# Stage-4 gather and scatter index staging on GpSimd: one slab copy per pass of twelve tiles

A Trainium2 kernel in raw Bass, reviewed for correctness before it was run.

## The reference

~~~python
import numpy as np
import jax
import jax.numpy as jnp
def _softmax(x, axis=-1):
    return jax.nn.softmax(x, axis=axis)
def _gelu(x):
    return jax.nn.gelu(x, approximate=True)
def _silu(x):
    return jax.nn.silu(x)
def _sigmoid(x):
    return jax.nn.sigmoid(x)
def _layernorm(x, axis=-1, eps=1e-05):
    m = jnp.mean(x, axis=axis, keepdims=True)
    v = jnp.var(x, axis=axis, keepdims=True)
    return (x - m) / jnp.sqrt(v + eps)
def _scatter_add(tgt, idx, src, axis=0):
    return tgt.at[idx].add(src)
def _segment_sum(src, seg, n):
    return jax.ops.segment_sum(src, seg, n)
kernel_name = 'mk_seq_preln_d1_jaxref_r4_345135'
def setup_inputs(seed: int=0):
    np.random.seed(seed)
    _w = jnp.asarray
    def _L0_attn_setup():
        import jax, jax.numpy as jnp
        import numpy as np
        EPS = 1e-12
        def _ln(x, g, b):
            m = x.mean(-1, keepdims=True)
            v = x.var(-1, keepdims=True)
            return (x - m) / jnp.sqrt(v + EPS) * g + b
        def _shift(x):
            return jnp.pad(x[:, :-1], ((0, 0), (1, 0), (0, 0)))
        key = jax.random.key(seed)
        ks = jax.random.split(key, 20)
        B, T, H = (4, 512, 512)
        I = 4 * H
        f32 = jnp.float32
        def gamma(k):
            return 1.0 + 0.1 * jax.random.normal(k, (H,), f32)
        def beta(k):
            return 0.1 * jax.random.normal(k, (H,), f32)
        def w(k, i, o):
            return 0.02 * jax.random.normal(k, (i, o), f32)
        return {'x': jax.random.normal(ks[0], (B, T, H), f32), 'ln1_g': gamma(ks[1]), 'ln1_b': beta(ks[2]), 'ln2_g': gamma(ks[3]), 'ln2_b': beta(ks[4]), 'tm_g': gamma(ks[5]), 'tm_b': beta(ks[6]), 'time_decay': -(0.2 + jax.random.uniform(ks[7], (H,), f32)), 'time_first': jax.random.uniform(ks[8], (H,), f32), 'Wk': w(ks[9], H, H), 'Wv': w(ks[10], H, H), 'Wr': w(ks[11], H, H), 'Wo': w(ks[12], H, H), 'bo': jnp.zeros((H,), f32), 'cm_g': gamma(ks[13]), 'cm_b': beta(ks[14]), 'Wck': w(ks[15], H, I), 'Wcv': w(ks[16], I, H), 'Wcr': w(ks[17], H, H)}
    _L0_attn_in = _L0_attn_setup()
    def _L0_ffn_setup():
        import jax, jax.numpy as jnp
        import numpy as np
        B, S, H = (2, 512, 512)
        E, I = (32, 256)
        SI = 1024
        K = 4
        G = 4
        TKG = 2
        SCALE = 2.5
        def _relu2(v):
            r = jax.nn.relu(v)
            return r * r
        key = jax.random.key(seed)
        ks = jax.random.split(key, 7)
        w = 0.02
        return {'x': jax.random.normal(ks[0], (B, S, H), jnp.float32), 'gate_w': jax.random.normal(ks[1], (H, E), jnp.float32) * w, 'e_bias': jax.random.normal(ks[2], (E,), jnp.float32) * 0.01, 'Wu': jax.random.normal(ks[3], (E, H, I), jnp.float32) * w, 'Wd': jax.random.normal(ks[4], (E, I, H), jnp.float32) * w, 'Wsu': jax.random.normal(ks[5], (H, SI), jnp.float32) * w, 'Wsd': jax.random.normal(ks[6], (SI, H), jnp.float32) * w}
    _L0_ffn_in = _L0_ffn_setup()
    _d = {'L0_attn_x': _L0_attn_in['x'], 'L0_attn_ln1_g': _L0_attn_in['ln1_g'], 'L0_attn_ln1_b': _L0_attn_in['ln1_b'], 'L0_attn_ln2_g': _L0_attn_in['ln2_g'], 'L0_attn_ln2_b': _L0_attn_in['ln2_b'], 'L0_attn_tm_g': _L0_attn_in['tm_g'], 'L0_attn_tm_b': _L0_attn_in['tm_b'], 'L0_attn_time_decay': _L0_attn_in['time_decay'], 'L0_attn_time_first': _L0_attn_in['time_first'], 'L0_attn_Wk': _L0_attn_in['Wk'], 'L0_attn_Wv': _L0_attn_in['Wv'], 'L0_attn_Wr': _L0_attn_in['Wr'], 'L0_attn_Wo': _L0_attn_in['Wo'], 'L0_attn_bo': _L0_attn_in['bo'], 'L0_attn_cm_g': _L0_attn_in['cm_g'], 'L0_attn_cm_b': _L0_attn_in['cm_b'], 'L0_attn_Wck': _L0_attn_in['Wck'], 'L0_attn_Wcv': _L0_attn_in['Wcv'], 'L0_attn_Wcr': _L0_attn_in['Wcr'], 'L0_ffn_gate_w': _L0_ffn_in['gate_w'], 'L0_ffn_e_bias': _L0_ffn_in['e_bias'], 'L0_ffn_Wu': _L0_ffn_in['Wu'], 'L0_ffn_Wd': _L0_ffn_in['Wd'], 'L0_ffn_Wsu': _L0_ffn_in['Wsu'], 'L0_ffn_Wsd': _L0_ffn_in['Wsd']}
    _x0 = _d['L0_attn_x']
    _d['L0_attn_x'] = jax.random.normal(jax.random.fold_in(jax.random.key(seed), 1), (1, 2048, 512), dtype=_x0.dtype)
    del _x0
    return _d
def reference(L0_attn_x, L0_attn_ln1_g, L0_attn_ln1_b, L0_attn_ln2_g, L0_attn_ln2_b, L0_attn_tm_g, L0_attn_tm_b, L0_attn_time_decay, L0_attn_time_first, L0_attn_Wk, L0_attn_Wv, L0_attn_Wr, L0_attn_Wo, L0_attn_bo, L0_attn_cm_g, L0_attn_cm_b, L0_attn_Wck, L0_attn_Wcv, L0_attn_Wcr, L0_ffn_gate_w, L0_ffn_e_bias, L0_ffn_Wu, L0_ffn_Wd, L0_ffn_Wsu, L0_ffn_Wsd):
    def _L0_attn_ref(x, ln1_g, ln1_b, ln2_g, ln2_b, tm_g, tm_b, time_decay, time_first, Wk, Wv, Wr, Wo, bo, cm_g, cm_b, Wck, Wcv, Wcr):
        import jax, jax.numpy as jnp
        import numpy as np
        EPS = 1e-12
        def _ln(x, g, b):
            m = x.mean(-1, keepdims=True)
            v = x.var(-1, keepdims=True)
            return (x - m) / jnp.sqrt(v + EPS) * g + b
        def _shift(x):
            return jnp.pad(x[:, :-1], ((0, 0), (1, 0), (0, 0)))
        B, T, H = x.shape
        x1 = _ln(x, ln1_g, ln1_b)
        xln = _ln(x1, tm_g, tm_b)
        xs = _shift(xln)
        mix = xln * time_first + xs * (1.0 - time_first)
        v = xln @ Wv
        r = jax.nn.sigmoid(mix @ Wr)
        dec = jnp.exp(time_decay[None, :] * (T - 1 - jnp.arange(T))[:, None])
        vmix = jnp.einsum('bth,th->bh', v, dec)[:, None, :]
        time_out = r * (vmix @ Wo + bo)
        x2 = x + time_out
        xc = _ln(_ln(x2, ln2_g, ln2_b), cm_g, cm_b)
        xcs = _shift(xc)
        kc = jnp.square(jax.nn.relu(xcs @ Wck))
        vc = kc @ Wcv
        rc = jax.nn.sigmoid(xc @ Wcr)
        return x2 + rc * vc
    def _L0_ffn_ref(x, gate_w, e_bias, Wu, Wd, Wsu, Wsd):
        import jax, jax.numpy as jnp
        import numpy as np
        B, S, H = (2, 512, 512)
        E, I = (32, 256)
        SI = 1024
        K = 4
        G = 4
        TKG = 2
        SCALE = 2.5
        def _relu2(v):
            r = jax.nn.relu(v)
            return r * r
        orig_shape = x.shape
        h = x.reshape(-1, H)
        T = h.shape[0]
        logits = h @ gate_w
        scores = jax.nn.sigmoid(logits)
        sfc = scores + e_bias[None, :]
        per_group = sfc.reshape(T, G, E // G)
        group_scores = jnp.sum(jax.lax.top_k(per_group, 2)[0], axis=-1)
        _, gidx = jax.lax.top_k(group_scores, TKG)
        group_mask = jnp.sum(jax.nn.one_hot(gidx, G, dtype=sfc.dtype), axis=1)
        score_mask = jnp.repeat(group_mask, E // G, axis=-1)
        sfc_masked = jnp.where(score_mask > 0, sfc, 0.0)
        _, topk_idx = jax.lax.top_k(sfc_masked, K)
        topk_w = jnp.take_along_axis(scores, topk_idx, axis=1)
        topk_w = topk_w / (jnp.sum(topk_w, axis=-1, keepdims=True) + 1e-20)
        topk_w = topk_w * SCALE
        combine = jnp.zeros((T, E), scores.dtype).at[jnp.arange(T)[:, None], topk_idx].add(topk_w)
        up = jnp.einsum('th,ehi->tei', h, Wu)
        act = _relu2(up)
        routed = jnp.einsum('tei,te,eih->th', act, combine, Wd)
        shared = _relu2(h @ Wsu) @ Wsd
        out = (routed + shared).reshape(orig_shape)
        return out
    x = L0_attn_x
    x = x + _L0_attn_ref(_layernorm(x, axis=-1), L0_attn_ln1_g, L0_attn_ln1_b, L0_attn_ln2_g, L0_attn_ln2_b, L0_attn_tm_g, L0_attn_tm_b, L0_attn_time_decay, L0_attn_time_first, L0_attn_Wk, L0_attn_Wv, L0_attn_Wr, L0_attn_Wo, L0_attn_bo, L0_attn_cm_g, L0_attn_cm_b, L0_attn_Wck, L0_attn_Wcv, L0_attn_Wcr)
    x = x + _L0_ffn_ref(_layernorm(x, axis=-1), L0_ffn_gate_w, L0_ffn_e_bias, L0_ffn_Wu, L0_ffn_Wd, L0_ffn_Wsu, L0_ffn_Wsd)
    return x
_drawn_inputs = setup_inputs
def setup_inputs(seed=0):
    import zlib
    import numpy as np
    out = dict(_drawn_inputs(seed))
    spreads = {'L0_attn_bo': (0.0, 0.296)}
    factors = {'L0_attn_ln1_g': 6.438,
     'L0_attn_ln1_b': 4.013,
     'L0_attn_ln2_g': 6.96,
     'L0_attn_ln2_b': 7.138,
     'L0_attn_tm_g': 6.871,
     'L0_attn_tm_b': 3.463,
     'L0_attn_time_decay': 2.994,
     'L0_attn_time_first': 7.429,
     'L0_attn_Wr': 4.038,
     'L0_attn_cm_g': 6.785,
     'L0_attn_cm_b': 7.145,
     'L0_attn_Wcr': 4.062,
     'L0_ffn_e_bias': 25.789,
     'L0_ffn_gate_w': 4.668,
     'L0_ffn_Wu': 4.704,
     'L0_ffn_Wd': 4.264,
     'L0_ffn_Wsu': 2.911}
    for name, (base, spread) in spreads.items():
        noise = np.random.default_rng([zlib.crc32(name.encode()), seed]).standard_normal(out[name].shape)
        drawn = base * np.exp(spread * noise) if base else spread * noise
        out[name] = jnp.asarray(drawn.astype(out[name].dtype))
    for name, factor in factors.items():
        out[name] = (out[name] * factor).astype(out[name].dtype)
    return out
~~~

## The kernel before

This version passed the check below.

Parts that the change does not touch are left out, as marked.

~~~python
import concourse.bass as bass
from concourse import mybir
from contextlib import ExitStack
F = mybir.dt.float32
R = mybir.dt.float32r
HALF = mybir.dt.float16
I32 = mybir.dt.int32
U32 = mybir.dt.uint32
ALU = mybir.AluOpType
ACT = mybir.ActivationFunctionType
AX = mybir.AxisListType.X
P = 128
T, H = 2048, 512
NT = T // P
BT = 4
NB = NT // BT
BLK = BT * P
C = H // P
CI = 2048
NCI = CI // P
SI = 1024
NSI = SI // P
E, EI, TOPK, GROUPS = 32, 256, 4, 4
ROUTE_SCALE = 2.5
EPS_OUT, EPS_IN = 1e-5, 1e-12
SLOT_TILES = T * TOPK // P + E
GROUP = 12
GROUP_MUL, GROUP_SHIFT = (1 << 17) // GROUP + 1, 17
PACK = 6
OWNER_BITS = 5
assert E == 1 << OWNER_BITS and SLOT_TILES % GROUP == 0 and GROUP % 4 == 0
assert all(n * GROUP_MUL >> GROUP_SHIFT == n // GROUP and n * GROUP_MUL < 1 << 24 for n in range(SLOT_TILES))
KB = 1024
# ... lines 34 to 46 left out
def program(nc, a, out, scratch):
    ctx = ExitStack()
    sem_names = {}
    def sem(name):
        if name not in sem_names:
            sem_names[name] = ctx.enter_context(nc.semaphore(name))
# ... lines 53 to 55 left out
    with ctx:
        z_d = scratch("z_d", [T, H])
        wcv_d = scratch("wcv_d", [NCI, P, 2 * H])
        xp_d = scratch("xp_d", [T, H])
        h_d = scratch("h_d", [T, H])
        hT_d = scratch("hT_d", [NB, P, 2, C, BLK])
        z_rows, xp_rows, h_rows = (m.rearrange("(b j p) d -> b p j d", j=BT, p=P) for m in (z_d, xp_d, h_d))
        base_d = scratch("base_d", [T, H])
        y_d = scratch("y_d", [T * TOPK + 2 * P, H])
        y_rows = y_d[0:T * TOPK].rearrange("(n p k) d -> n p (k d)", p=P, k=TOPK)
        base_rows = base_d.rearrange("(b j p) d -> b p j d", j=BT, p=P)
        ident = at("ident", [P, P], F, 200.5)
        onesq = at("onesq", [P, P], F, 201)
        sbc = at("sbc", [P, H], F, 201.5)
        tf = at("tf", [P, C], F, 203.5)
        omtf = at("omtf", [P, C], F, 203.53125)
        ages = at("ages", [P, NT], F, 203.5625)
        mean0 = at("mean0", [P, NT], F, 203.625)
        rstd0 = at("rstd0", [P, NT], F, 203.6875)
        zrow = at("zrow", [P, H], HALF, 203.75)
        nsc = at("nsc", [P, 16, BT], F, 204.75)
        nsci = at("nsci", [P, 2, BT], I32, 205)
        bns = at("bns", [P, BT, 6], F, 205.0625)
        bna = at("bna", [P, BT, 2], F, 205.1875)
        tri = at("tri", [P, P], F, 205.25)
        wck = [at(f"wck_{s}", [P, C, CI], R, 32 * n) for n, s in enumerate(("hi", "lo"))]
        wcr = [at(f"wcr_{s}", [P, C, H], R, 64 + 8 * n) for n, s in enumerate(("hi", "lo"))]
        g1b = at("g1b", [P, 4, H], F, 80)
        tdb = at("tdb", [P, H], F, 88)
        bob = at("bob", [P, H], F, 205.75)
        xb = at("xb", [P, BT, H], F, 92)
        x1 = at("x1", [P, BT, H], F, 100)
        xln = at("xln", [P, BT, H], F, 108)
        dec = at("dec", [P, BT, H], F, 116)
        xlnT = at("xlnT", [P, C, BLK + 1], F, 124)
        mx = at("mx", [P, C, BLK], F, 132.25)
        mixT = [at(f"mixT_{s}", [P, C, BLK], R, 140.25 + 8 * n) for n, s in enumerate(("hi", "lo"))]
        zo = at("zo", [P, 2, H], F, 156.25)
        wr = [at(f"wr_{s}", [P, C, H], R, 160.25 + 8 * n) for n, s in enumerate(("hi", "lo"))]
        raw = at("raw", [P, C * H], F, 176.25)
        stage = at("stage", [P, C, 2, H], R, 184.25)
        wv = at("wv", [P, C, H], F, 80)
        wo = at("wo", [P, C, H], F, 88)
        pv = at("pv", [P, C, H], F, 128)
        vmb = at("vmb", [P, C, P], F, 136)
        vm = at("vm", [P, C], F, 138)
        vring = at("vring", [P, 4, 2 * H], R, 80)
        g2b = at("g2b", [P, 4, H], F, 96)
        f1 = at("f1", [P, 2, BT, H], F, 104)
        f2 = at("f2", [P, BT, H], F, 120)
        hb = at("hb", [P, BT, H], F, 128)
        xcT = [at(f"xcT_{s}", [P, C, BLK + 1], R, 136 + 8.0625 * n) for n, s in enumerate(("hi", "lo"))]
        rc = at("rc", [P, BT, H], F, 152.5)
        ra = at("ra", [P, 2, BLK], F, 160.5)
        ksp = [at(f"ksp_{s}", [P, 2, BLK], R, 164.5 + 4 * n) for n, s in enumerate(("hi", "lo"))]
        hT = [at(f"hT_{c}", [P, 2, BLK], R, kb) for c, kb in enumerate((172.5, 176.5, 196, 186))]
        gw = [at(f"gw_{s}", [P, C, E], R, 180.5 + 0.5 * n) for n, s in enumerate(("hi", "lo"))]
        gwf = at("gwf", [P, C, E], F, 181.5)
        sgT = at("sgT", [E, BLK], F, 182)
        tmp = at("tmp", [P, BT, H], F, 186)
        scores = at("scores", [P, NT, E], F, 194)
        wsu = [at(f"wsu_{s}", [P, C, SI], R, 16 * n) for n, s in enumerate(("hi", "lo"))]
        wsd = [at(f"wsd_{s}", [P, NSI, H], R, 32 + 16 * n) for n, s in enumerate(("hi", "lo"))]
        hTb = at("hTb", [P, 2, 2, C, BLK], R, 64)
        xps = at("xps", [P, BT, H], F, 104)
        so = at("so", [P, BT, H], F, 112)
        raw3 = [at("raw3a", [P, 2, C * 2 * P], F, 120), at("raw3b", [P, 2, C * 2 * P], F, 96)]
        big = [at(f"big{n}", [P, NT, E], F, kb) for n, kb in enumerate((186, 188, 190, 192, 196, 198))]
        cmp4 = at("cmp4", [P, E, E], F, 186)
        hot_p = at("hot_p", [P, 2, NT, P], HALF, 172.5)
        hot_q = at("hot_q", [P, 2, NT, SLOT_TILES], HALF, 152.5)
        iota_p = at("iota_p", [P, P], F, 180.5)
        iota_q = at("iota_q", [P, SLOT_TILES], F, 181)
        token = at("token", [P, NT], F, 181.375)
        four = at("four", [P, NT], F, 181.4375)
        before = at("before", [P, GROUPS, GROUPS], F, 181.5)
        top8 = at("top8", [P, NT, 8], F, 181.5625)
        ebias = at("ebias", [P, E], F, 182.0625)
        small = at("small", [P, 8, NT * GROUPS], F, 182.1875)
        smi = at("smi", [P, 2, NT * GROUPS], I32, 184.1875)
        slot_i = at("slot_i", [P, TOPK, NT], I32, 184.6875)
        share = at("share", [P, TOPK, NT], F, 184.9375)
        ends_i = at("ends_i", [P, E], I32, 185.1875)
        owner_i = at("owner_i", [P, SLOT_TILES], I32, 185.3125)
        passes_i = at("passes_i", [P, 2], I32, 185.6875)
        ids = at("ids", [P, SLOT_TILES], I32, 206.0)
        rows_i = at("rows_i", [P, SLOT_TILES], I32, 206.5)
        spare = at("spare", [P, SLOT_TILES], F, 207)
        hot_f = [at(f"hot_f{k}", [P, NT, SLOT_TILES], HALF, kb) for k, kb in enumerate((100.5, 96))]
        wu4 = at("wu4", [P, 4, C * EI], F, 120)
        wd4 = at("wd4", [P, 4, EI // P * H], F, 136)
        xg = [at(f"xg{n}", [P, H], F, kb) for n, kb in enumerate((96, 98, 18, 20))]
        xT4 = at("xT4", [P, 2, C * P], F, 0)
        a4 = at("a4", [P, 2, EI], F, 8)
        aT4 = at("aT4", [P, 2, 2, EI], R, 10)
        yo = at("yo", [P, 2, H], F, 14)
        wds = at("wds", [P, 2, 2, EI // P * H], R, 34)
        idc = at("idc", [P, 4], I32, 100.0)
        idy = at("idy", [P, 2], I32, 100.125)
        yg = at("yg", [P, 4, TOPK * H], F, 104)
        acc = at("acc", [P, NT, H], F, 64)
        bank = [ctx.enter_context(nc.psum_tensor(f"bank{i}", [P, 512], F)) for i in range(8)]
        block = ctx.enter_context(nc.Block())
        RSQRT_STEPS = 3 + 9
        def rsqrt(dve, st, v, y):
            half, t = nsci[:, 0], nsc[:, 15]
            st.do(nc.vector.tensor_scalar(half, v.bitcast(I32), 1, None, ALU.logical_shift_right))
            st.sync()
            st.do(nc.vector.tensor_scalar(nsci[:, 1], half, -1.0, float(0x5F3759DF), ALU.mult, ALU.add))
            st.sync()
            st.do(nc.vector.tensor_copy(y, nsci[:, 1].bitcast(F)))
            for _ in range(3):
                st.sync()
                st.do(nc.vector.scalar_tensor_tensor(out=t, in0=y, scalar=-0.5, in1=y, op0=ALU.mult, op1=ALU.mult))
                st.sync()
                st.do(nc.vector.tensor_tensor(t, t, v, ALU.mult))
                st.sync()
                st.do(nc.vector.scalar_tensor_tensor(out=y, in0=t, scalar=1.5, in1=y, op0=ALU.add, op1=ALU.mult))
            st.sync()
        STATS_STEPS = 2 * BT + 1
        NORM_A = STATS_STEPS + 2 * RSQRT_STEPS + 6
        NORM_B = STATS_STEPS + RSQRT_STEPS + 3 * BT - 1
        S1 = NORM_A + NORM_B
        def stats(dve, st, src, eps):
            for j in range(BT):
                st.do(nc.vector.bn_stats(bns[:, j], src[:, j]))
            st.sync(apart=True)
            for j in range(BT):
                st.do(nc.vector.bn_aggr(bna[:, j], bns[:, j]))
            st.sync()
            st.do(nc.vector.tensor_scalar(nsc[:, 1], bna[:, :, 1], eps, None, ALU.add))
            st.sync()
        def dve_norms_a(dve, b):
            st = Steps(dve, sem("s1_dve"), b * S1)
            dve.wait_ge(sem("x_in"), 16 * b + 16)
            stats(dve, st, xb, EPS_OUT)
            rsqrt(dve, st, nsc[:, 1], nsc[:, 2])
            mean_b, rstd_b = mean0[:, bass.ds(b * BT, BT)], rstd0[:, bass.ds(b * BT, BT)]
            st.do(nc.vector.tensor_scalar(mean_b, bna[:, :, 0], 1.0, None, ALU.mult))
            st.do(nc.vector.tensor_scalar(rstd_b, nsc[:, 2], 1.0, None, ALU.mult))
            st.do(nc.vector.tensor_tensor(nsc[:, 3], nsc[:, 2], nsc[:, 2], ALU.mult))
            st.sync()
            st.do(nc.vector.tensor_tensor(nsc[:, 3], nsc[:, 3], bna[:, :, 1], ALU.mult))
            st.sync()
            st.do(nc.vector.tensor_scalar(nsc[:, 3], nsc[:, 3], EPS_IN, None, ALU.add))
            st.sync()
            rsqrt(dve, st, nsc[:, 3], nsc[:, 4])
            st.do(nc.vector.tensor_tensor(nsc[:, 4], nsc[:, 4], nsc[:, 2], ALU.mult))
            st.sync()
            assert st.k == NORM_A, (st.k, NORM_A)
        def dve_norms_b(dve, b):
            st = Steps(dve, sem("s1_dve"), b * S1 + NORM_A)
            for j in range(BT):
                i = nc.vector.scalar_tensor_tensor(out=x1[:, j], in0=xb[:, j], scalar=bna[:, j, 0:1],
                                                   in1=g1b[:, 0], op0=ALU.subtract, op1=ALU.mult)
                i.then_inc(sem("x_free"), 1) if j == BT - 1 else st.do(i)
            dve.wait_ge(sem("x_free"), b + 2)
            for j in range(BT):
                st.do(nc.vector.scalar_tensor_tensor(out=x1[:, j], in0=x1[:, j], scalar=nsc[:, 4, j:j + 1],
                                                     in1=g1b[:, 1], op0=ALU.mult, op1=ALU.add))
            st.sync()
            stats(dve, st, x1, EPS_IN)
            rsqrt(dve, st, nsc[:, 1], nsc[:, 2])
            for j in range(BT):
                st.do(nc.vector.scalar_tensor_tensor(out=x1[:, j], in0=x1[:, j], scalar=bna[:, j, 0:1],
                                                     in1=g1b[:, 2], op0=ALU.subtract, op1=ALU.mult))
            st.sync()
            dve.wait_ge(sem("m_done"), b + 1)
            for j in range(BT):
                nc.vector.scalar_tensor_tensor(out=xln[:, j], in0=x1[:, j], scalar=nsc[:, 2, j:j + 1],
                                               in1=g1b[:, 3], op0=ALU.mult, op1=ALU.add).then_inc(sem("xln_in"), 1)
            dve.wait_ge(sem("xln_in"), b * BT + BT)
            assert st.k == NORM_B, (st.k, NORM_B)
        def dve_mix(dve, b):
            for c in range(C):
                dve.wait_ge(sem("xt_in"), b * C + c + 3)
                nc.vector.scalar_tensor_tensor(out=mx[:, c], in0=xlnT[:, c, 0:BLK], scalar=omtf[:, c:c + 1],
                                               in1=mx[:, c], op0=ALU.mult, op1=ALU.add).then_inc(sem("mix_in"), 1)
            dve.wait_ge(sem("mix_in"), b * C + C)
            nc.vector.tensor_scalar(xlnT[:, :, 0:1], xlnT[:, :, BLK:BLK + 1], 1.0, None,
                                    ALU.mult).then_inc(sem("xt_free"), 1)
        def stage1_vector(dve):
            nc.vector.memset(xlnT[:, :, 0:1], 0.0).then_inc(sem("carry0"), 1)
            dve_norms_a(dve, 0)
            dve.wait_ge(sem("par_in"), 16 * 7)
            dve.wait_ge(sem("cst"), 5)
            nc.vector.tensor_scalar(omtf[:], tf[:], -1.0, 1.0, ALU.mult, ALU.add).then_inc(sem("omtf"), 1)
            dve.wait_ge(sem("omtf"), 1)
            dve.wait_ge(sem("carry0"), 1)
            dve_norms_b(dve, 0)
            with dve.Fori(1, NB) as b:
                dve_norms_a(dve, b)
                dve_mix(dve, b - 1)
                dve_norms_b(dve, b)
# ... lines 250 to 315 left out
        def stage1_gpsimd(pool):
            nc.gpsimd.memset(ident[:], 0.0).then_inc(sem("cst"), 1)
            nc.gpsimd.memset(onesq[:], 1.0).then_inc(sem("cst"), 1)
            nc.gpsimd.memset(zrow[:], 0.0).then_inc(sem("cst"), 1)
            pool.wait_ge(sem("cst"), 3)
            nc.gpsimd.affine_select(out=ident[:], in_=ident[:], compare_op=ALU.not_equal, fill=1.0, base=0,
                                    pattern=[[-1, P]], channel_multiplier=1).then_inc(sem("cst"), 1)
            nc.gpsimd.affine_select(out=tri[:], in_=onesq[:], compare_op=ALU.is_gt, fill=0.0, base=0,
                                    pattern=[[1, P]], channel_multiplier=-1).then_inc(sem("cst"), 1)
            nc.gpsimd.iota(ages[:], [[-P, NT]], base=T - 1, channel_multiplier=-1,
                           allow_small_or_imprecise_dtypes=True).then_inc(sem("ages_in"), 1)
            pool.sem_inc(sem("mixlo_in"), 4)
            pool.wait_ge(sem("whi"), 1)
            nc.gpsimd.tensor_tensor(wr[1][:].rearrange("p c n -> p (c n)"), raw[:],
                                    wr[0][:].rearrange("p c n -> p (c n)"), ALU.subtract).then_inc(sem("wlo"), 1)
            with pool.Fori(0, NB) as b:
                wait_apart(pool, sem("whi"), 2 * b + 2)
                nc.gpsimd.tensor_tensor(wck[1][:, bass.ds(b, 1)].rearrange("p a n -> p (a n)"), raw[:],
                                        wck[0][:, bass.ds(b, 1)].rearrange("p a n -> p (a n)"),
                                        ALU.subtract).then_inc(sem("wlo"), 1)
                for c in range(C):
                    pool.wait_ge(sem("mixhi_in"), b * C + c + 1)
                    nc.gpsimd.tensor_tensor(mixT[1][:, c], mx[:, c], mixT[0][:, c],
                                            ALU.subtract).then_inc(sem("mixlo_in"), 1)
                pool.wait_ge(sem("whi"), 2 * b + 3)
                nc.gpsimd.tensor_tensor(stage[:, :, 1], raw[:].rearrange("p (c n) -> p c n", c=C),
                                        stage[:, :, 0], ALU.subtract).then_inc(sem("wlo"), 1)
            pool.wait_ge(sem("whi"), 2 * NB + 2)
            nc.gpsimd.tensor_tensor(wcr[1][:].rearrange("p c n -> p (c n)"), raw[:],
                                    wcr[0][:].rearrange("p c n -> p (c n)"), ALU.subtract).then_inc(sem("wlo"), 1)
        def pe_block1(pe, b, last=False):
# ... lines 347 to 385 left out
        def stage1_tensor(pe):
            pe.sem_inc(sem("m_done"), 1)
            pe.wait_ge(sem("cst"), 5)
            for c in range(C):
# ... lines 390 to 407 left out
        def stage1_sync(sp):
# ... lines 409 to 416 left out
            for name, credit in (("x_free", 1), ("xt_free", 1), ("xt_in", 2), ("z_free", 2), ("zo_st0", 16),
                                 ("zo_st1", 16), ("wst", 16)):
                sp.sem_inc(sem(name), credit)
            sp.wait_ge(sem("wlo"), 1)
            sp.dma_start(raw[:], wck_rows[0]).then_inc(sem("raw_in"), 16)
# ... lines 422 to 468 left out
        TH_AT = 3
        FRONT, TAIL = 4 * BT + 2 * (STATS_STEPS + RSQRT_STEPS) + 3 * BT, STATS_STEPS + RSQRT_STEPS
# ... lines 471 to 628 left out
        def pool_inner(pool, n, i):
            pool.wait_ge(sem("khi_in"), n + 1)
            nc.gpsimd.tensor_tensor(ksp[1][:, i % 2], ra[:, i % 2], ksp[0][:, i % 2],
                                    ALU.subtract).then_inc(sem("klo_in"), 1)
        def stage2_gpsimd(pool):
# ... lines 634 to 761 left out
        def stage2_sync(sp):
            for name, credit in (("u_in", 4), ("h_st", 16), ("kc_free", 2), ("klo_in", 2), ("vc_done", 2),
                                 ("loTH_in", 8), ("ht_st", 16),
                                 ("bs_st", 16), ("xt4", 2), ("u4", 2), ("r4", 2), ("at4", 2), ("al4", 2),
                                 ("d4", 2), ("y4", 2)):
                sp.sem_inc(sem(name), credit)
            sp.wait_ge(sem("wlo"), 2 * NB + 2)
            sp.dma_start(gwf[:], square("L0_ffn_gate_w")).then_inc(sem("gwf_in"), 16)
# ... lines 770 to 778 left out
        BETWEEN_AT = 2
# ... lines 780 to 854 left out
        def pool_numbers(pool):
            pool.wait_ge(sem("sc_in"), NB)
            nc.gpsimd.iota(iota_p[:], [[1, P]], base=0, channel_multiplier=0, allow_small_or_imprecise_dtypes=True)
            nc.gpsimd.iota(iota_q[:], [[1, SLOT_TILES]], base=0, channel_multiplier=0, allow_small_or_imprecise_dtypes=True)
            nc.gpsimd.iota(token[:], [[P, NT]], base=0, channel_multiplier=1, allow_small_or_imprecise_dtypes=True)
            nc.gpsimd.iota(four[:], [[TOPK, NT]], base=0, channel_multiplier=0, allow_small_or_imprecise_dtypes=True)
            nc.gpsimd.iota(spare[:], [[0, SLOT_TILES // 2], [P, 2]], base=T * TOPK + 1, channel_multiplier=1,
                           allow_small_or_imprecise_dtypes=True)
            nc.gpsimd.memset(before[:], 1.0).then_inc(sem("num_in"), 1)
            pool.wait_ge(sem("num_in"), 1)
            nc.gpsimd.affine_select(out=before[:], in_=before[:], compare_op=ALU.is_gt, fill=0.0, base=0,
                                    pattern=[[1, GROUPS], [-1, GROUPS]], channel_multiplier=0).then_inc(sem("num_in"), 1)
        def pool_block3(pool, b, first=False, last=False):
            for i in range(NSI):
                pool_inner(pool, N3 + b * NSI + i, i)
                if first and i < 4:
                    lo3(pool, nc.gpsimd, ORDER3[4 + i])
                if first and i == TH_AT + 2:
                    pool_numbers(pool)
# ... lines 874 to 876 left out
            for j in range(BT):
                pool.wait_ge(sem("sh_in"), b * BT + j + 1)
                nc.gpsimd.tensor_tensor(so[:, j], so[:, j], xps[:, j], ALU.add).then_inc(sem("bs_in"), 1)
        def stage3_gpsimd(pool):
            pool_block3(pool, 0, first=True)
# ... lines 882 to 901 left out
        def landed(sp, r, s):
            wait_apart(sp, sem(f"w4_in{s}"), 32 * r + 32)
            sp.sem_inc(sem("win"), 1)
        def first_experts(sp):
            sp.wait_ge(sem("wsu_lo1"), 2)
# ... lines 907 to 946 left out
        def routing_vector(dve):
# ... lines 948 to 1048 left out
            for k in range(TOPK):
                if k >= 2:
                    dve.wait_ge(sem("ids_mm"), k - 1)
                col = lambda m: m[:, k * NT:(k + 1) * NT]
                st.do(v.tensor_tensor(hot_p[:, k % 2], iota_p[:].unsqueeze(1).to_broadcast([P, NT, P]),
                                      col(r).unsqueeze(2).to_broadcast([P, NT, P]), ALU.is_equal))
                shape_q = [P, NT, SLOT_TILES]
                run(v.tensor_tensor(hot_f[k % 2][:], iota_q[:].unsqueeze(1).to_broadcast(shape_q),
                                    col(q).unsqueeze(2).to_broadcast(shape_q), ALU.is_equal))
                v.tensor_tensor(hot_q[:, k % 2], hot_f[k % 2][:], token[:].unsqueeze(2).to_broadcast(shape_q),
                                ALU.mult).then_inc(sem("hot_in"), 1)
# ... lines 1060 to 1065 left out
            run(v.tensor_scalar(owner, owner, float(E - 1), None, ALU.min))
            single = small[:, 6:8].rearrange("p a b -> p (a b)")[:, 0:SLOT_TILES].bitcast(I32)
            shifted = smi[:].rearrange("p a b -> p (a b)")[:, 0:SLOT_TILES]
            run(v.tensor_copy(single, owner))
# ... lines 1070 to 1080 left out
            dve.wait_ge(sem("ids_mm"), TOPK)
            v.tensor_copy(ids[:], bank[6][:, 0:SLOT_TILES]).then_inc(sem("ids_in"), 1)
            choice, other_row = (small[:, n:n + 2].rearrange("p a b -> p (a b)")[:, 0:SLOT_TILES] for n in (0, 2))
            run(v.tensor_copy(choice, bank[7][:, 0:SLOT_TILES]))
# ... lines 1085 to 1090 left out
            run(v.scalar_tensor_tensor(out=choice, in0=choice, scalar=-1.0, in1=other_row, op0=ALU.add, op1=ALU.add))
            v.tensor_copy(rows_i[:], choice).then_inc(sem("rows_in"), 1)
        N4 = N3 + NB * NSI
        def passes_of(engine):
            return engine.value_load(passes_i[0:1, 0:1], min_val=E // GROUP - 1, max_val=PASSES - 1)
        PASSES = SLOT_TILES // GROUP
# ... lines 1097 to 1106 left out
        def stage4_tensor(pe):
            def tin(g, u, s):
                pe.wait_ge(sem(f"xg_in{s}"), (g - s) * 4 + 16)
                pe.wait_ge(sem("xt4"), g + 1)
                for c in range(C):
# ... lines 1112 to 1137 left out
                turn(g, u)
            pe.wait_ge(sem("sh_in"), NB * BT)
            pe.wait_ge(sem("owner_in"), 1)
            passes = passes_of(pe)
            tin(0, 0, 0)
            up(0, 0, first_owners(pe, 1)[0])
            tin(1, 1, 1)
            turn(0, 0)
            with pe.Fori(0, PASSES - 1) as i, pe.If(i < passes):
                for k, e in owners(pe, GROUP * i + 1):
                    step(GROUP * i + 1 + k, (1 + k) % 2, e, (2 + k) % 4)
            rest = GROUP * passes
            last = rest + GROUP - 1
            for k, e in owners(pe, rest + 1, GROUP - 1):
                if k < GROUP - 2:
                    step(rest + 1 + k, (1 + k) % 2, e, (2 + k) % 4)
            up(last, 1, e)
            down(last - 1, 0)
            turn(last, 1)
            down(last, 1)
        def stage4_scalar(act):
            def x_in(g, u):
                act.wait_ge(sem("t4"), g + 1)
                act.wait_ge(sem("u4"), g + 1)
                nc.scalar.activation(xT4[:, u], bank[u][:], ACT.Copy).then_inc(sem("xt4"), 1)
            def relu(g, u):
                act.wait_ge(sem("u4"), g + 3)
                act.wait_ge(sem("at4"), g + 1)
                nc.scalar.activation(a4[:, u], bank[2 + u][:, 0:EI], ACT.Relu).then_inc(sem("r4"), 1)
            def a_hi(g, u):
                act.wait_ge(sem("at4"), g + 3)
                act.wait_ge(sem("d4"), g + 1)
                nc.scalar.activation(aT4[:, u, 0], bank[4 + u][:, 0:EI], ACT.Copy).then_inc(sem("ah4"), 1)
            def w_hi(g, u, e):
                act.wait_ge(sem("d4"), g + 1)
                wait_apart(act, sem("win"), e + 1)
                nc.scalar.activation(wds[:, u, 0], slot_of(wd4, e), ACT.Copy).then_inc(sem("wh4"), 1)
            def take_y(g, u, first=False):
                act.wait_ge(sem("d4"), g + 3)
                if not first:
                    act.wait_ge(sem(f"y_st{u}"), (g - u) * 8)
                nc.scalar.activation(yo[:, u], bank[6 + u][:], ACT.Copy).then_inc(sem("y4"), 1)
            def step(g, u, e, more=True, first=False):
                a_hi(g - 1, 1 - u)
                w_hi(g, u, e)
                relu(g, u)
                if more:
                    x_in(g + 1, 1 - u)
                take_y(g - 1, 1 - u, first)
            act.wait_ge(sem("vc_done"), 2 + N4)
            act.wait_ge(sem("owner_in"), 1)
            passes = passes_of(act)
            e0, e1, e2 = first_owners(act, 3)
            w_hi(0, 0, e0)
            x_in(0, 0)
            relu(0, 0)
            x_in(1, 1)
            step(1, 1, e1, first=True)
            step(2, 0, e2, first=True)
            with act.Fori(0, PASSES - 1) as i, act.If(i < passes):
                for k, e in owners(act, GROUP * i + 3):
                    step(GROUP * i + 3 + k, (1 + k) % 2, e)
            rest = GROUP * passes
            last = rest + GROUP - 1
            for k, e in owners(act, rest + 3, GROUP - 3):
                step(rest + 3 + k, (1 + k) % 2, e, more=k < GROUP - 4)
            a_hi(last, 1)
            take_y(last, 1)
        def stage4_vector(dve):
            def square4(g, u):
                dve.wait_ge(sem("r4"), g + 3)
                nc.vector.tensor_tensor(a4[:, u], a4[:, u], a4[:, u], ALU.mult).then_inc(sem("s4"), 1)
            def a_lo(g, u):
                dve.wait_ge(sem("ah4"), g + 1)
                nc.vector.tensor_tensor(aT4[:, u, 1], bank[4 + u][:, 0:EI], aT4[:, u, 0],
                                        ALU.subtract).then_inc(sem("al4"), 1)
            def w_lo(g, u, e):
                dve.wait_ge(sem("wh4"), g + 1)
                nc.vector.tensor_tensor(wds[:, u, 1], slot_of(wd4, e), wds[:, u, 0], ALU.subtract).then_inc(sem("wl4"), 1)
            def step(g, u, e):
                a_lo(g - 1, 1 - u)
                square4(g, u)
                w_lo(g, u, e)
            dve.wait_ge(sem("owner_in"), 1)
            passes = passes_of(dve)
            w_lo(0, 0, first_owners(dve, 1)[0])
            square4(0, 0)
            with dve.Fori(0, PASSES - 1) as i, dve.If(i < passes):
                for k, e in owners(dve, GROUP * i + 1):
                    step(GROUP * i + 1 + k, (1 + k) % 2, e)
            rest = GROUP * passes
            last = rest + GROUP - 1
            for k, e in owners(dve, rest + 1, GROUP - 1):
                step(rest + 1 + k, (1 + k) % 2, e)
            a_lo(last, 1)
        def gather(pool, g, s):
            nc.gpsimd.tensor_copy(idc[:, s:s + 1], ids[:, bass.ds(g, 1)]).then_inc(sem("idc_in"), 1)
            wait_apart(pool, sem("idc_in"), g + 1)
            pool.indirect_dma_start(out=xg[s][:], out_offset=None, in_=h_d,
                                    in_offset=bass.IndirectOffsetOnAxis(ap=idc[:, s:s + 1].bitcast(U32), axis=0)
                                    ).then_inc(sem(f"xg_in{s}"), 16)
        def first_gathers(pool):
            pool.wait_ge(sem("ids_in"), 1)
            pool.wait_ge(sem("h_st"), 16 * NB + 16)
            gather(pool, 0, 0)
            gather(pool, 1, 1)
        def stage4_gpsimd(pool):
            def scatter(g, u):
                wait_apart(pool, sem("y4"), g + 3)
                nc.gpsimd.tensor_copy(idy[:, u:u + 1], rows_i[:, bass.ds(g, 1)]).then_inc(sem("idy_in"), 1)
                wait_apart(pool, sem("idy_in"), g + 1)
                pool.indirect_dma_start(out=y_d, out_offset=bass.IndirectOffsetOnAxis(ap=idy[:, u:u + 1].bitcast(U32), axis=0),
                                        in_=yo[:, u], in_offset=None).then_inc(sem(f"y_st{u}"), 16)
            def fetch(g, s):
                wait_apart(pool, sem("t4"), g - 3)
                gather(pool, g, s)
            pool.wait_ge(sem("owner_in"), 1)
            pool.wait_ge(sem("rows_in"), 1)
            passes = passes_of(pool)
            pool.wait_ge(sem("vc_done"), 2 + N4)
            gather(pool, 2, 2)
            gather(pool, 3, 3)
            with pool.Fori(0, PASSES - 1) as i, pool.If(i < passes):
                for k in range(GROUP):
                    fetch(GROUP * i + k + 4, k % 4)
                    scatter(GROUP * i + k, k % 2)
            rest = GROUP * passes
            for k in range(GROUP):
                if k < GROUP - 4:
                    fetch(rest + k + 4, k % 4)
                scatter(rest + k, k % 2)
        def stage4_sync(sp):
            base_load(sp)
            sp.wait_ge(sem("owner_in"), 1)
            with sp.Fori(1, E // 4) as r:
                for s in range(4):
                    end = sp.value_load(ends_i[0:1, bass.ds(4 * r + s - 4, 1)], min_val=1, max_val=SLOT_TILES)
                    wait_apart(sp, sem("d4"), end + 2)
                    load(sp, 4 * r + s, s)
                    landed(sp, r if s else r - 1, (s - 1) % 4)
            landed(sp, E // 4 - 1, 3)
        YRING = 4
        def base_load(sp):
            sp.wait_ge(sem("bs_st"), 16 * NB + 16)
            sp.wait_ge(sem("kc_in"), N4)
            for b in range(NB):
                sp.dma_start(acc[:, b * BT:(b + 1) * BT], base_rows[b]).then_inc(sem("acc_in"), 16)
        def stage5_sync(sp):
            sp.wait_ge(sem("owner_in"), 1)
            passes = passes_of(sp)
            for u in range(2):
                wait_apart(sp, sem(f"y_st{u}"), 8 * GROUP * passes + 8 * GROUP)
            def fetch(n, u):
                sp.dma_start(yg[:, u], y_rows[bass.ds(n, 1)].rearrange("a p m -> (a p) m")).then_inc(sem(f"yg_in{u}"), 16)
            for u in range(YRING):
                fetch(u, u)
            with sp.Fori(1, NT // YRING) as i:
                for u in range(YRING):
                    wait_apart(sp, sem("o5"), TOPK * (YRING * i + u - u % 2 - YRING + 2))
                    fetch(YRING * i + u, u)
        def stage5_vector(dve):
            dve.wait_ge(sem("acc_in"), 16 * NB)
            with dve.Fori(0, NT // YRING) as i:
                for pair in range(0, YRING, 2):
                    first = TOPK * (YRING * i + pair)
                    for u in (pair, pair + 1):
                        wait_apart(dve, sem(f"yg_in{u}"), 16 * i + 16)
                    for k in range(TOPK):
                        for u in (pair, pair + 1):
                            if k:
                                wait_apart(dve, sem("o5"), first + 2 * k + u - pair - 1)
                            row = acc[:, bass.ds(YRING * i + u, 1)].rearrange("p a d -> p (a d)")
                            nc.vector.scalar_tensor_tensor(out=row, in0=yg[:, u, k * H:(k + 1) * H],
                                                           scalar=share[:, k, bass.ds(YRING * i + u, 1)], in1=row,
                                                           op0=ALU.mult, op1=ALU.add).then_inc(sem("o5"), 1)
        def stage5_scalar(act):
            pair_rows = out[0].rearrange("(n t p) d -> n p t d", t=2, p=P)
            with act.Fori(0, NT // 2) as n:
                wait_apart(act, sem("o5"), 2 * TOPK * n + 2 * TOPK)
                act.dma_start(pair_rows[bass.ds(n, 1)].rearrange("a p t d -> p (a t) d"),
                              acc[:, bass.ds(2 * n, 2)]).then_inc(sem("o_st"), 16)
            act.wait_ge(sem("o_st"), 16 * (NT // 2))
        @block.sync
        def _(sp):
            stage1_sync(sp)
            stage2_sync(sp)
            stage3_sync(sp)
            stage4_sync(sp)
            stage5_sync(sp)
        @block.gpsimd
        def _(pool):
            stage1_gpsimd(pool)
            stage2_gpsimd(pool)
            stage3_gpsimd(pool)
            stage4_gpsimd(pool)
        @block.scalar
        def _(act):
            stage1_scalar(act)
            stage2_scalar(act)
            stage3_scalar(act)
            stage4_scalar(act)
            stage5_scalar(act)
        @block.vector
        def _(dve):
            front = stage1_vector(dve)
            stage2_vector(dve, front)
            routing_vector(dve)
            stage4_vector(dve)
            stage5_vector(dve)
        @block.tensor
        def _(pe):
            stage1_tensor(pe)
            stage2_tensor(pe)
            stage3_tensor(pe)
            stage4_tensor(pe)
def kernel(**inputs):
    import numpy as _np
    import concourse.bacc as _bacc
    from concourse import mybir as _mybir
    from concourse.bass_utils import run_bass_kernel_spmd as _run
    nc = _bacc.Bacc("TRN2", target_bir_lowering=False, num_devices=1)
    arrays, args = {}, {}
    for name, value in inputs.items():
        v = _np.ascontiguousarray(value)
        arrays[f"in_{name}"] = v
        args[name] = nc.dram_tensor(f"in_{name}", v.shape, _mybir.dt.from_np(v.dtype), kind="ExternalInput").ap()
    out = nc.dram_tensor("out", (1, T, H), _mybir.dt.float32, kind="ExternalOutput").ap()
    program(nc, args, out, lambda name, shape: nc.dram_tensor(name, shape, F).ap())
# ... lines 1366 to 1368 left out
~~~

## The change

In the expert stage every gather and every scatter used to copy one column of row numbers into a small fixed-address tile and wait for that copy. The new version copies a whole pass of row numbers at once: twelve columns of `ids` into `idc` and twelve of `rows_i` into `idy`. Each indirect DMA then takes its offsets from a static column. Four extra columns of `idc` serve the first four gathers. The old slab is released by gather completions on one side, and on the other by a new engine-side semaphore, `y_given`, which the scatters raise.

~~~diff
--- before.py
+++ after.py
@@ -149,10 +149,10 @@
         a4 = at("a4", [P, 2, EI], F, 8)
         aT4 = at("aT4", [P, 2, 2, EI], R, 10)
         yo = at("yo", [P, 2, H], F, 14)
         wds = at("wds", [P, 2, 2, EI // P * H], R, 34)
-        idc = at("idc", [P, 4], I32, 100.0)
-        idy = at("idy", [P, 2], I32, 100.125)
+        idc = at("idc", [P, GROUP + 4], I32, 100.0)
+        idy = at("idy", [P, GROUP], I32, 100.125)
         yg = at("yg", [P, 4, TOPK * H], F, 104)
         acc = at("acc", [P, NT, H], F, 64)
         bank = [ctx.enter_context(nc.psum_tensor(f"bank{i}", [P, 512], F)) for i in range(8)]
         block = ctx.enter_context(nc.Block())
@@ -1229,44 +1229,58 @@
             last = rest + GROUP - 1
             for k, e in owners(dve, rest + 1, GROUP - 1):
                 step(rest + 1 + k, (1 + k) % 2, e)
             a_lo(last, 1)
-        def gather(pool, g, s):
-            nc.gpsimd.tensor_copy(idc[:, s:s + 1], ids[:, bass.ds(g, 1)]).then_inc(sem("idc_in"), 1)
-            wait_apart(pool, sem("idc_in"), g + 1)
+        def gather(pool, s, col):
             pool.indirect_dma_start(out=xg[s][:], out_offset=None, in_=h_d,
-                                    in_offset=bass.IndirectOffsetOnAxis(ap=idc[:, s:s + 1].bitcast(U32), axis=0)
+                                    in_offset=bass.IndirectOffsetOnAxis(ap=idc[:, col:col + 1].bitcast(U32), axis=0)
                                     ).then_inc(sem(f"xg_in{s}"), 16)
         def first_gathers(pool):
             pool.wait_ge(sem("ids_in"), 1)
+            nc.gpsimd.tensor_copy(idc[:, GROUP:GROUP + 4], ids[:, 0:4]).then_inc(sem("idc_in"), 1)
+            wait_apart(pool, sem("idc_in"), 1)
             pool.wait_ge(sem("h_st"), 16 * NB + 16)
-            gather(pool, 0, 0)
-            gather(pool, 1, 1)
+            gather(pool, 0, GROUP)
+            gather(pool, 1, GROUP + 1)
         def stage4_gpsimd(pool):
-            def scatter(g, u):
+            def scatter(g, k):
                 wait_apart(pool, sem("y4"), g + 3)
-                nc.gpsimd.tensor_copy(idy[:, u:u + 1], rows_i[:, bass.ds(g, 1)]).then_inc(sem("idy_in"), 1)
-                wait_apart(pool, sem("idy_in"), g + 1)
-                pool.indirect_dma_start(out=y_d, out_offset=bass.IndirectOffsetOnAxis(ap=idy[:, u:u + 1].bitcast(U32), axis=0),
-                                        in_=yo[:, u], in_offset=None).then_inc(sem(f"y_st{u}"), 16)
-            def fetch(g, s):
+                u = k % 2
+                pool.indirect_dma_start(out=y_d, out_offset=bass.IndirectOffsetOnAxis(ap=idy[:, k:k + 1].bitcast(U32), axis=0),
+                                        in_=yo[:, u], in_offset=None, engine_sem=sem("y_given")).then_inc(sem(f"y_st{u}"), 16)
+            def fetch(g, k):
                 wait_apart(pool, sem("t4"), g - 3)
-                gather(pool, g, s)
+                gather(pool, k % 4, k)
+            def fetch_slab(i, n):
+                for s in range(4):
+                    wait_apart(pool, sem(f"xg_in{s}"), 16 * (GROUP // 4) * i + 16)
+                nc.gpsimd.tensor_copy(idc[:, 0:n], ids[:, bass.ds(GROUP * i + 4, n)]).then_inc(sem("idc_in"), 1)
+                wait_apart(pool, sem("idc_in"), i + 2)
+            def scatter_slab(i):
+                wait_apart(pool, sem("y_given"), GROUP * i + 1)
+                nc.gpsimd.tensor_copy(idy[:], rows_i[:, bass.ds(GROUP * i, GROUP)]).then_inc(sem("idy_in"), 1)
+                wait_apart(pool, sem("idy_in"), i + 1)
+            pool.sem_inc(sem("y_given"), 1)
             pool.wait_ge(sem("owner_in"), 1)
             pool.wait_ge(sem("rows_in"), 1)
             passes = passes_of(pool)
             pool.wait_ge(sem("vc_done"), 2 + N4)
-            gather(pool, 2, 2)
-            gather(pool, 3, 3)
+            gather(pool, 2, GROUP + 2)
+            gather(pool, 3, GROUP + 3)
             with pool.Fori(0, PASSES - 1) as i, pool.If(i < passes):
+                fetch_slab(i, GROUP)
                 for k in range(GROUP):
-                    fetch(GROUP * i + k + 4, k % 4)
-                    scatter(GROUP * i + k, k % 2)
-            rest = GROUP * passes
+                    fetch(GROUP * i + k + 4, k)
+                    if k == 0:
+                        scatter_slab(i)
+                    scatter(GROUP * i + k, k)
+            fetch_slab(passes, GROUP - 4)
             for k in range(GROUP):
                 if k < GROUP - 4:
-                    fetch(rest + k + 4, k % 4)
-                scatter(rest + k, k % 2)
+                    fetch(GROUP * passes + k + 4, k)
+                if k == 0:
+                    scatter_slab(passes)
+                scatter(GROUP * passes + k, k)
         def stage4_sync(sp):
             base_load(sp)
             sp.wait_ge(sem("owner_in"), 1)
             with sp.Fori(1, E // 4) as r:
~~~

## The check

The check is the build for the chip, then a run in the instruction-level simulator with its race detector on. The run must end, and the outputs must be finite and agree with the reference within bounds. The ways it can end:

A. it passes
B. a data race: two accesses to the same memory (SBUF, PSUM or DRAM) that nothing orders, a PSUM bank conflict among them
C. a semaphore race: a wait that different increments can meet, or an increment or clear that is not ordered with a wait and can change what the wait sees
D. deadlock or hang: instructions wait on each other for ever, whether the build finds the cycle, the simulator stops, or the run times out
E. NaN or inf turns up in an output or on the way
F. wrong values: finite, but they differ from the reference by more than the check allows
G. a read of memory that was never written or still holds another tile's data, or an access out of bounds
H. the build refuses the kernel: no space, an operand or instruction that the hardware rules do not allow, or a check of the builder such as low-precision accumulation
I. the chip stops the program with an error

## The review, before the run

**Reuse of `idy` (least trust).** `scatter_slab(i)` overwrites all twelve columns while scatters 12i-2 and 12i-1 may still be in flight. `take_y` guarantees only that scatter g-2 has landed before tile g's output is ready, so y_st does not cover it. The guard is `wait_apart(pool, sem("y_given"), GROUP * i + 1)`, raised through `engine_sem=sem("y_given")`.
- The count is exact if the increment is 1 per scatter: one credit plus 12i scatters gives 12i+1, so the wait needs every earlier one. For i = 0, 1, 7 that is 1, 13, 85.
- The credit comes from the Pool's own `sem_inc`, ahead of the wait in program order.
- The Trainium skill's DMA page says Q7 cores compute SWDGE descriptors. Offsets are therefore consumed at generation, and an engine-side signal is the right event to wait for.
- Two things are not proved by visible code: that the builder takes this argument beside `then_inc`, and that the detector ties the offset read to this signal rather than to DMA completion.

**Reuse of `idc`.** Before `fetch_slab(i)`, each slot s has had 1 + 3i gathers, so xg_in{s} tops out at 48i+16. The wait is `16 * (GROUP // 4) * i + 16`, the same number. All readers of columns 0–11 have finished. Columns 12–15 are written once, and gathers 2 and 3 read them later. Safe.

**Copy-to-DMA order.** `idc_in` is 1 after `first_gathers` and i+2 after `fetch_slab(i)`. `idy_in` is i+1 after `scatter_slab(i)`. The waits are 1, `i + 2` and `i + 1`, all exact. The Trainium skill's GPSIMD page requires such a wait between Pool instructions that cross cores, and it is kept.

**Indices.** Fetch k of slab i uses column k = `ids[12i+4+k]` and slot k%4, which equals (12i+k+4)%4. Scatter k uses `rows_i[12i+k]` and u = k%2, the parity of g because GROUP is even. In the loop i ≤ 6, so the `ids` slice ends at 88. In the tail `passes` ≤ 7, so the slices end at 84+4+8 = 96 and 84+12 = 96. Both fit SLOT_TILES = 96. The tail copies eight columns and fetches eight.

**Trip counts.** The loop runs slabs 0 to passes-1 and the tail runs slab `passes`. Each u gets 6(passes+1) scatters, so y_st{u} ends at 96(passes+1), which is what `stage5_sync` waits for.

**Deadlock.** `fetch_slab` waits only for gathers already issued, and `scatter_slab` only for scatters already issued. Neither needs a later consumer. The t4 and y4 waits keep their values and order.

**Data buffers.** `xg` is still guarded by `wait_apart(pool, sem("t4"), g - 3)`. `yo` is still guarded by y4 and y_st. The two alternating spare-row blocks of `y_d` are still ordered: scatter g waits for y4, and `take_y(g)` waited for scatter g-2.

**Layout.** `idc` takes 64 bytes at 100.0 KB and ends at 100.0625. `idy` takes 48 bytes at 100.125 and ends near 100.172. `hot_f0` starts at 100.5, `xg1` ends at 100, and `hot_f1` ends at 99. Both tiles lie in the second half of `raw3b`, as before, and the first write still comes behind `ids_in`. The wider tiles touch no new neighbour.

**Uninitialised reads and dtypes.** `ids` and `rows_i` are filled across all 96 columns before `ids_in` and `rows_in`. `first_gathers` waits for the former and `stage4_gpsimd` for the latter. The copies are int32 to int32 with small values, as before. Offset operands remain [P, 1].

**Semaphore races.** Every new wait equals the total issued so far, so no subset of increments can meet it early. Later increments are issued behind it by the same engine.

Chances: A 0.68, B 0.11, C 0.05, D 0.03, E 0.01, F 0.02, G 0.01, H 0.08, I 0.01.

Forecast: A.

## The result

The version failed with a data race.

~~~text
RaceCondition: Single-core race (core 0)
WRITE(idy_158) without proper synchronization with prior op READ(idy_158) that updates y_st1 to 96, but this WRITE only waited on y_st1 >= 80.
Prior Instruction I-1418 :  PL DMACopy out=[dt.float32@y_d_set:[[512, 8448], [1, 512]]] in=[dt.float32@yo_155_set+512:[[1024, 128], [1, 512]], dt.uint32@idy_158_set+11:[[12, 128], [1, 1]], R[Pool_last_index_1416]] queue=qPoolDynamic mode=Copy oob_is_err=True cce_op=AluOpType.bypass single_packet=False ant_dge_precooked=False  update:S[y_st1]+=16 update:S[y_given]++1
Current Instruction I-1271 :  PL TensorCopy out=[dt.int32@idy_158_set:[[12, 128], [1, 12]]] in=[dt.int32@rows_i_142_set:R[Pool_tmp_1274][[96, 128], [1, 12]]]  update:S[idy_in]++1
~~~

## The repair

A later version passed the same check. Against the failing version:

~~~diff
--- before.py
+++ after.py
@@ -1224,67 +1224,76 @@
             square4(0, 0)
             with dve.Fori(0, PASSES - 1) as i, dve.If(i < passes):
                 for k, e in owners(dve, GROUP * i + 1):
                     step(GROUP * i + 1 + k, (1 + k) % 2, e)
             rest = GROUP * passes
             last = rest + GROUP - 1
             for k, e in owners(dve, rest + 1, GROUP - 1):
                 step(rest + 1 + k, (1 + k) % 2, e)
             a_lo(last, 1)
-        def gather(pool, s, col):
-            pool.indirect_dma_start(out=xg[s][:], out_offset=None, in_=h_d,
+        HALF_PASS = GROUP // 2
+        def gather(pool, k, col):
+            pool.indirect_dma_start(out=xg[k % 4][:], out_offset=None, in_=h_d,
                                     in_offset=bass.IndirectOffsetOnAxis(ap=idc[:, col:col + 1].bitcast(U32), axis=0)
-                                    ).then_inc(sem(f"xg_in{s}"), 16)
+                                    ).then_inc(sem(f"xg_in{k % 4}"), 16)
         def first_gathers(pool):
             pool.wait_ge(sem("ids_in"), 1)
             nc.gpsimd.tensor_copy(idc[:, GROUP:GROUP + 4], ids[:, 0:4]).then_inc(sem("idc_in"), 1)
-            wait_apart(pool, sem("idc_in"), 1)
+            nc.gpsimd.tensor_copy(idc[:, 0:HALF_PASS], ids[:, 4:4 + HALF_PASS]).then_inc(sem("idc_in"), 1)
+            wait_apart(pool, sem("idc_in"), 2)
             pool.wait_ge(sem("h_st"), 16 * NB + 16)
             gather(pool, 0, GROUP)
             gather(pool, 1, GROUP + 1)
         def stage4_gpsimd(pool):
             def scatter(g, k):
                 wait_apart(pool, sem("y4"), g + 3)
-                u = k % 2
                 pool.indirect_dma_start(out=y_d, out_offset=bass.IndirectOffsetOnAxis(ap=idy[:, k:k + 1].bitcast(U32), axis=0),
-                                        in_=yo[:, u], in_offset=None, engine_sem=sem("y_given")).then_inc(sem(f"y_st{u}"), 16)
+                                        in_=yo[:, k % 2], in_offset=None).then_inc(sem(f"y_st{k % 2}"), 16)
             def fetch(g, k):
                 wait_apart(pool, sem("t4"), g - 3)
-                gather(pool, k % 4, k)
-            def fetch_slab(i, n):
-                for s in range(4):
-                    wait_apart(pool, sem(f"xg_in{s}"), 16 * (GROUP // 4) * i + 16)
-                nc.gpsimd.tensor_copy(idc[:, 0:n], ids[:, bass.ds(GROUP * i + 4, n)]).then_inc(sem("idc_in"), 1)
-                wait_apart(pool, sem("idc_in"), i + 2)
-            def scatter_slab(i):
-                wait_apart(pool, sem("y_given"), GROUP * i + 1)
-                nc.gpsimd.tensor_copy(idy[:], rows_i[:, bass.ds(GROUP * i, GROUP)]).then_inc(sem("idy_in"), 1)
-                wait_apart(pool, sem("idy_in"), i + 1)
-            pool.sem_inc(sem("y_given"), 1)
+                gather(pool, k, k)
+            def slab(tile, of, name, at, n, first, counted):
+                nc.gpsimd.tensor_copy(tile[:, at:at + n], of[:, bass.ds(first, n)]).then_inc(sem(name), 1)
+                wait_apart(pool, sem(name), counted)
+            def second_half(i, n):
+                for k in range(4):
+                    wait_apart(pool, sem(f"xg_in{k}"), 4 * GROUP * i + 16)
+                slab(idc, ids, "idc_in", HALF_PASS, n, GROUP * i + 4 + HALF_PASS, 2 * i + 3)
+                for u in range(2):
+                    wait_apart(pool, sem(f"y_st{u}"), 8 * GROUP * i + 16)
+                slab(idy, rows_i, "idy_in", HALF_PASS, HALF_PASS, GROUP * i + HALF_PASS, 2 * i + 2)
+            def next_first_half(i):
+                for k in range(4):
+                    wait_apart(pool, sem(f"xg_in{k}"), 4 * GROUP * i + (48 if k < 2 else 32))
+                slab(idc, ids, "idc_in", 0, HALF_PASS, GROUP * i + GROUP + 4, 2 * i + 4)
+                for u in range(2):
+                    wait_apart(pool, sem(f"y_st{u}"), 8 * GROUP * i + 48)
+                slab(idy, rows_i, "idy_in", 0, HALF_PASS, GROUP * i + GROUP, 2 * i + 3)
             pool.wait_ge(sem("owner_in"), 1)
             pool.wait_ge(sem("rows_in"), 1)
             passes = passes_of(pool)
+            slab(idy, rows_i, "idy_in", 0, HALF_PASS, 0, 1)
             pool.wait_ge(sem("vc_done"), 2 + N4)
             gather(pool, 2, GROUP + 2)
             gather(pool, 3, GROUP + 3)
             with pool.Fori(0, PASSES - 1) as i, pool.If(i < passes):
-                fetch_slab(i, GROUP)
                 for k in range(GROUP):
+                    if k == HALF_PASS - 1:
+                        second_half(i, HALF_PASS)
+                    if k == HALF_PASS + 2:
+                        next_first_half(i)
                     fetch(GROUP * i + k + 4, k)
-                    if k == 0:
-                        scatter_slab(i)
                     scatter(GROUP * i + k, k)
-            fetch_slab(passes, GROUP - 4)
             for k in range(GROUP):
+                if k == HALF_PASS - 1:
+                    second_half(passes, HALF_PASS - 4)
                 if k < GROUP - 4:
                     fetch(GROUP * passes + k + 4, k)
-                if k == 0:
-                    scatter_slab(passes)
                 scatter(GROUP * passes + k, k)
         def stage4_sync(sp):
             base_load(sp)
             sp.wait_ge(sem("owner_in"), 1)
             with sp.Fori(1, E // 4) as r:
                 for s in range(4):
                     end = sp.value_load(ends_i[0:1, bass.ds(4 * r + s - 4, 1)], min_val=1, max_val=SLOT_TILES)
                     wait_apart(sp, sem("d4"), end + 2)
                     load(sp, 4 * r + s, s)
~~~

## Which parts matter

Each of these was run through the same check:

- only the part of the repair at lines 1233 to 1236 (from `def gather(pool, s, col):`) of the failing version: failed with a data race, as before
- the repair without its part at lines 1240 to 1240 (from `wait_apart(pool, sem("idc_in"), 1)`) of the failing version: read memory that it had not written, or went out of bounds ("RuntimeError: Attempt to read data for sbuf tensor idc_157 (id: 114) accessed memory that's potentially conflicting with /   - raw3b_117 (line 55, ")
- the repair without its part at lines 1266 to 1266 (from `pool.wait_ge(sem("vc_done"), 2 + N4)`) of the failing version: read memory that it had not written, or went out of bounds ("RuntimeError: Attempt to read data for sbuf tensor idy_158 (id: 115) accessed memory that's potentially conflicting with /   - raw3b_117 (line 55, ")

## Why

**The fault.** `scatter_slab(i)` rewrites all of `idy` behind one guard, `wait_apart(pool, sem("y_given"), GROUP * i + 1)`. The previous readers of `idy` are the scatters' indirect DMAs. Their completion semaphores are `y_st0` and `y_st1`. `y_given` is the separate `engine_sem` signal.

**The arithmetic of the message.** The prior read is at `idy_158_set+11`, so column 11, a scatter with k = 11 and u = 1. In the first slab the odd scatters are k = 1, 3, 5, 7, 9 and 11, and six times 16 is 96. The message says this read "updates y_st1 to 96", so it is scatter 11 of slab 0. The write is the next copy into `idy`, `scatter_slab(1)`, the first reuse of the tile.

The 80 is what the Pool engine knew by way of `y4`.
- Before issuing scatter 11 it waited for `y4` at 14, so `take_y(11, 1)` had run.
- That call waits for `y_st1` at `(g - u) * 8`, which is 80.
- The first wait in that chain for 96 is in `take_y(13, 1)`, and the Pool learns of it only at scatter 13, after the slab copy.

So scatter 11 is not known to have completed when columns 0 to 11 are overwritten. The wait for `y_given` at 13 had been met, and the prior instruction lists `update:S[y_given]++1`. The detector still did not accept it as the end of the read.

**What the change lost.** In the passing version, scatter g rewrote only column u. Its `y4` wait implied `y_st{u}` at 8(g − u), exactly the total of all earlier scatters of that parity. The slab copy widened the write to columns whose readers are more recent.

**What the repair does.** It drops `engine_sem` and `y_given`, and refills `idy` in halves behind completion waits.
- `second_half(i, n)` runs at k = 5 and rewrites columns 6 to 11. Their last readers ended the previous pass at 96i on each `y_st{u}`. The wait is `8 * GROUP * i + 16`, one scatter more than needed.
- `next_first_half(i)` runs at k = 8 and rewrites columns 0 to 5. Their readers are three scatters of each parity in this pass. The wait is `8 * GROUP * i + 48`, exactly those.

This orders the write after the reading DMAs complete, so it is a cure and does not merely quiet the check. Splitting into halves also lets those waits look back to older scatters instead of the one just issued.

**Parts that do not bear on the race.** The `gather` rewrite alone left the race as before. The two prefills, of `idc[:, 0:HALF_PASS]` in `first_gathers` and of `idy` before the `vc_done` wait, are needed because the loop no longer fills the first half at its start. Leaving out either gave a read conflicting with `raw3b`, a different failure. In the failing version `idc` already waited on `xg_in`, which the gathers raise on completion. `fetch_slab(1)` precedes `scatter_slab(1)` in Pool order, and no race on `idc` was reported.

**A smaller repair, not run.** Keep the whole slab and replace the `y_given` wait in `scatter_slab(i)` with waits for `y_st0` and `y_st1` at 96i. All those scatters are already issued, so nothing can block them, but the Pool would stall on the last one.

**Not settled.** No run isolated the `y_st` waits. When `engine_sem` rises relative to the offset read is not shown. Nor is it shown whether the detector ignores such a signal always or only for this read.

## On a chip

The evidence does not settle this. The Trainium skill's DMA page says Q7 cores compute SWDGE descriptors, so if `y_given` rises only after a scatter's offsets have been read, the overwrite does no harm. If it rises earlier, a scatter could write its rows of `y_d` at the next slab's row numbers, and nothing shown says when `engine_sem` fires.

## The review in hindsight

The review named the right place and the right doubt, then chose another letter. It put `idy` first as least trusted and saw that `y_st` did not cover scatters 12i-2 and 12i-1. It also listed as unproved "that the detector ties the offset read to this signal rather than to DMA completion". It still gave B only 0.11.

The step that went wrong is "an engine-side signal is the right event to wait for". That was inferred from who computes descriptors, not from any line or page that says what `engine_sem` orders. The `y_given` count was exact, but an exact count on a signal of unknown meaning closes nothing.

The code offered two signs before any run. The same change guards `idc` by the completion semaphores `xg_in{s}`, while `idy` alone relies on the new signal. The old `scatter` was covered by completion through `y4`: 8(g − u) is the full earlier total for its one column. Working out i = 1 gives 80 known against 96 needed on `y_st1`, the very numbers of the message.

The checks of indices, `idc` reuse, trip counts and layout found no fault, and the runs shown do not contradict them.

## What to carry to other kernels

When small index copies are merged into one wide copy, recount the release for every column: a wait that covered the one column rewritten before may not cover the newest readers of the others. Treat an indirect DMA's offset tile as being read until that DMA's completion semaphore reaches its count, and compare that count with what the writing engine has waited for, chains through other engines included. An engine-side signal raised by the same DMA did not satisfy the race detector here. Refilling in halves lets the completion wait look back to older transfers.
